# A change to a kernel

A Trainium2 kernel in raw Bass. Each change is traced through the code before it is run; then its result is given, and at the end why.

## The inputs

The reference program's inputs, by name, type and shape:

~~~text
x: float32 [32, 128, 128]
ctx_1024: float32 [32, 77, 128]
mask_Bx1xSxS2_ff1: float32 [32, 1, 128, 77]
L0_attn_Wq: float32 [128, 128]
L0_attn_Wk: float32 [128, 128]
L0_attn_Wv: float32 [128, 128]
L0_attn_Wo: float32 [128, 128]
L0_attn_gn_weight: float32 [128]
L0_attn_gn_bias: float32 [128]
L0_xattn_wq_w: float32 [128, 128]
L0_xattn_wq_b: float32 [128]
L0_xattn_wk_w: float32 [128, 128]
L0_xattn_wk_b: float32 [128]
L0_xattn_wv_w: float32 [128, 128]
L0_xattn_wv_b: float32 [128]
L0_xattn_wo_w: float32 [128, 128]
L0_xattn_wo_b: float32 [128]
L0_ffn_ln1_g: float32 [128]
L0_ffn_ln1_b: float32 [128]
L0_ffn_attn_w: float32 [128, 128]
L0_ffn_ln2_g: float32 [128]
L0_ffn_ln2_b: float32 [128]
L0_ffn_gate_w: float32 [8, 128]
L0_ffn_gate_proj: float32 [8, 512, 128]
L0_ffn_up_proj: float32 [8, 512, 128]
L0_ffn_down_proj: float32 [8, 128, 512]
L1_attn_W_write: float32 [128, 128]
L1_attn_W_read: float32 [128, 128]
L1_attn_decay: float32 []
L1_attn_log_alpha: float32 []
L1_xattn_Wq: float32 [128, 128]
L1_xattn_Wk: float32 [128, 128]
L1_xattn_Wv: float32 [128, 128]
L1_xattn_Wp: float32 [128, 128]
L1_xattn_bp: float32 [128]
L1_xattn_lq1: float32 [4]
L1_xattn_lk1: float32 [4]
L1_xattn_lq2: float32 [4]
L1_xattn_lk2: float32 [4]
L1_xattn_subln_w: float32 [8]
L1_ffn_Wg: float32 [8, 128]
L1_ffn_W1: float32 [8, 256, 128]
L1_ffn_W2: float32 [8, 128, 256]
L1_ffn_W3: float32 [8, 256, 128]
~~~

## The kernel

This version passes the check below. Parts that the changes do not touch are left out, as marked.

~~~python
import math
from contextlib import ExitStack
import concourse.bass as bass
import numpy as np
from concourse import mybir
F32 = mybir.dt.float32
ALU = mybir.AluOpType
ACT = mybir.ActivationFunctionType
AX = mybir.AxisListType
RMAX = bass.bass_isa.ReduceOp.max
P = 128
class Engines:
    ORDER = ("sync", "tensor", "vector", "scalar", "gpsimd")
    def __init__(self, nc, ctx):
        self.nc, self.ctx = nc, ctx
        self.queue = {e: [] for e in self.ORDER}
        self.progress, self.count, self.last = {}, {}, {}
    def sem(self, name):
        return self.ctx.enter_context(self.nc.semaphore(name))
    def stage(self, name):
        for e in self.ORDER[1:]:
            self.progress[e] = self.sem(f"{name}_{e}_done")
            self.count[e] = 0
    def do(self, engine, what, *waits, tell=True):
        step = [[w for w in waits if w is not None], what, None, 1]
        self.queue[engine].append(step)
        if not tell:
            return None
        self.count[engine] += 1
        step[2] = self.progress[engine]
        token = (self.progress[engine], self.count[engine])
        self.last[engine] = token
        return token
    def dma(self, engine, name, out, in_, *waits, **how):
        s = self.sem(f"{name}_landed")
        self.queue[engine].append([[w for w in waits if w is not None],
                                   lambda e: e.dma_start(out, in_, **how), s, 16])
        return (s, 16)
    def wait(self, engine, *waits):
        self.queue[engine].append([[w for w in waits if w is not None], None, None, 0])
    def join(self):
        ends = dict(self.last)
        for e in self.ORDER:
            self.wait(e, *[t for f, t in ends.items() if f != e])
    def emit(self, block):
        def body(name):
            def run(eng):
                seen = {}
                for waits, what, s, by in self.queue[name]:
                    for ws, value in waits:
                        if seen.get(id(ws), 0) < value:
                            eng.wait_ge(ws, value)
                            seen[id(ws)] = value
                    if what is not None:
                        ins = what(eng)
                        if s is not None:
                            ins.then_inc(s, by)
# ... lines 58 to 62 left out
def build(nc, D, out):
    NB, S, C = D["x_tok"].shape[1], D["x_T"].shape[2], D["x_T"].shape[0]
    SK = D["ctx_T"].shape[2]
    GB = 4
    NG = NB // GB
    GN = GB * S
    EPS = 1e-5
    NE0, I0 = D["gate_T"].shape[1], D["gate_T"].shape[2]
    NE1, I1 = D["w1_T"].shape[1], D["w1_T"].shape[2]
    CAP = NB * S // NE1
    NEG = 1e9
    with ExitStack() as ctx:
        def sb(name, shape, dt=F32, scope=ctx):
            return scope.enter_context(nc.sbuf_tensor(name, shape, dt))
        E = Engines(nc, ctx)
        do = E.do
        ps = ctx.enter_context(nc.psum_tensor("ps", [P, 8, 512], F32))
# ... lines 80 to 98 left out
        EW = max(2 * NE0 * I0 + NE0 * I0, 2 * NE1 * I1 + NE1 * I1)
        expert_w = sb("expert_w", [P, EW])
        PJ = {n: i for i, n in enumerate(PROJ)}
        CO = {n: i for i, n in enumerate(COLS)}
        W = lambda n: proj[:, PJ[n], :]
# ... lines 104 to 109 left out
        l_xT = [E.dma("sync", f"x_T{h}", x_T[:, h * 16:h * 16 + 16, :], D["x_T"][:, h * 16:h * 16 + 16, :])
                for h in range(2)]
        l_picks = E.dma("sync", "picks", picks[:, :], D["picks"])
        l_cols = E.dma("sync", "cols", cols[:, :], D["cols"])
        l_mats = E.dma("sync", "mats", mats[:, :, :], D["mats"])
        gate_pad = sb("gate_pad_sb", [P, D["gate_pad"].shape[1]])
        iota16 = sb("iota16", [P, P], mybir.dt.float16)
        a_scope = ExitStack()
        decay_T = sb("decay_T", [P, 8, S], scope=a_scope)
        l_decay = E.dma("sync", "decay", decay_T[:, :, :], D["decay"])
        l_xtok = E.dma("sync", "x_tok", x_tok[:, :, :], D["x_tok"])
        l_ctx = E.dma("sync", "ctx_T", ctx_T[:, :, :], D["ctx_T"])
        l_rows = E.dma("sync", "rows", rows[:, :, :], D["rows"])
        l_gate_pad = E.dma("sync", "gate_pad", gate_pad[:, :], D["gate_pad"])
        l_gates = E.dma("sync", "gates", gates[:, :, :], D["gates"])
        l_lams = E.dma("sync", "lams", lams[:, :, :], D["lams"])
        n0 = NE0 * I0
        gate_T = expert_w[:, 0:n0].rearrange("p (e i) -> p e i", e=NE0)
        up_T = expert_w[:, n0:2 * n0].rearrange("p (e i) -> p e i", e=NE0)
        down_T = expert_w[:, 2 * n0:3 * n0].rearrange("p (e k c) -> p e k c", e=NE0, c=C)
        l_moe0 = [E.dma("sync", "gate_T", gate_T, D["gate_T"]), E.dma("sync", "up_T", up_T, D["up_T"]),
                  E.dma("sync", "down_T", down_T, D["down_T"])]
        iotas = picks[:, 14:14 + P]
        tokens = picks[:, 14 + P:14 + P + NB // 2]
        expert_of = picks[:, 30 + P:38 + P]
        powers = picks[:, 38 + P:38 + P + 27]
        t_i16 = do("gpsimd", lambda e: e.tensor_copy(iota16[:, :], iotas), l_picks)
        t_half = do("gpsimd", lambda e: e.memset(minus_half[:, :], -0.5))
        t_pad = do("gpsimd", lambda e: e.memset(x_Tp[:, 0:8], 0.0))
        def keep_busy(bank, times, *waits, n=512):
            for _ in range(times):
                do("tensor", lambda e: e.matmul(ps[:, bank, 0:n], filler[:, 0:P], filler[:, 0:n],
                                                start=True, stop=True), t_filler, *waits, tell=False)
        def group(G):
            return slice(G * GB, (G + 1) * GB)
        def layer_stats(G, ready):
            t = ready
            for b in range(G * GB, (G + 1) * GB):
                t = do("vector", lambda e, b=b: e.bn_stats(stats[:, b, :], x_tok[:, b, :]), ready)
            for b in range(G * GB, (G + 1) * GB):
                t2 = do("vector", lambda e, b=b: e.bn_aggr(mv[:, b, :], stats[:, b, :]), t)
            g = group(G)
            t3 = do("gpsimd", lambda e: e.tensor_scalar(veps[:, g], mv[:, g, 1], EPS, None, ALU.add), t2)
            return do("gpsimd", lambda e: e.tensor_tensor(rstd[:, g], veps[:, g], minus_half[:, 0:GB], ALU.pow),
                      t3, t_half)
        def residual(G, summand, ready, times=1.0):
            g = group(G)
            t = do("vector", lambda e: e.scalar_tensor_tensor(x_tok[:, g, :], x_tok[:, g, :], times, summand,
                                                              ALU.mult, ALU.add), ready, l_xtok)
            return t, layer_stats(G, t)
        def normalize(G, ready, dst=None, *waits):
            dst = x_tok if dst is None else dst
            for i, b in enumerate(range(G * GB, (G + 1) * GB)):
                o = dst[:, b, :] if dst is x_tok else dst[:, i, :]
                t = do("vector", lambda e, b=b, o=o: e.tensor_scalar(
                    o, x_tok[:, b, :], mv[:, b, 0:1], rstd[:, b:b + 1], ALU.subtract, ALU.mult), ready, *waits)
            return t
        def turn(src, bank, *waits):
            for i in range(GB):
                t = do("tensor", lambda e, i=i, tile=src(i): e.transpose(ps[:, bank, i * S:(i + 1) * S], tile, ident),
                       *waits, l_mats, tell=i == GB - 1)
            return t
        def bank4(bank):
            return ps[:, bank, :].rearrange("p (b c) -> p b c", b=GB)
        def renew_xT(G, ready, bank, bank_free):
            t = turn(lambda i: x_tok[:, G * GB + i, :], bank, ready, bank_free)
            return do("scalar", lambda e: e.copy(x_T[:, group(G), :], bank4(bank)), t)
        def output():
            for G in range(NG):
                stores.append(E.dma("sync", f"out{G}", out[:, group(G), :], x_tok[:, group(G), :], x_done[G]))
        stores = []
        rows_d = nc.dram_tensor("choice_rows", (NB * S, C), F32, kind="Internal").ap()
        sums_d = nc.dram_tensor("choice_sums", (NB * S, C), F32, kind="Internal").ap()
        row_store, sum_store = [], []
        x_done = [l_xtok] * NG
        xT_done = [l_xT[G * GB // 16] for G in range(NG)]
        E.stage("retention")
        NH, HD = 8, C // 8
        kT = sb("ret_kT", [P, 2, GN], scope=a_scope)
        qB = sb("ret_qB", [P, 2, 2, GN], scope=a_scope)
        vB = sb("ret_v", [P, 2, GB, 4, 2, 32], scope=a_scope)
        t_zero = do("gpsimd", lambda e: e.memset(vB[:, :, :, :, :, :], 0.0))
        aT = sb("ret_aT", [P, 3, 2, 2, S], scope=a_scope)
        yT = sb("ret_yT", [P, NB, S], scope=a_scope)
        ystat = sb("ret_ystat", [P, NB, 6], scope=a_scope)
        ymv = sb("ret_ymv", [P, NB, 2], scope=a_scope)
        small = sb("ret_small", [P, 8, NB], scope=a_scope)
        free7 = None
        qkv_ready = [[None] * 3 for _ in range(NG)]
        qk_free = [None, None]
        y_free = [None, None]
        av_done = [None] * (2 * NB + 4)
        group_used = [None] * (NG + 1)
        def ret_project(G, which):
            nonlocal free7
            s = G % 2
            old = group_used[G - 2] if G >= 2 else None
            rhs = x_T[:, group(G), :]
            if which == 0:
                t = do("tensor", lambda e: e.matmul(ps[:, 7, :], W("ret_q"), rhs, start=True, stop=True),
                       free7, l_proj, xT_done[G])
                for j in range(2):
                    free7 = do("scalar", lambda e, j=j: e.activation(
                        qB[:, s, j, :], ps[:, 7, :], ACT.Copy, scale=picks[:, j:j + 1]), t, old, l_picks)
            elif which == 1:
                t = do("tensor", lambda e: e.matmul(ps[:, 7, :], W("ret_k"), rhs, start=True, stop=True), free7)
                free7 = do("scalar", lambda e: e.copy(kT[:, s, :], ps[:, 7, :]), t, old)
            else:
                for i in range(GB):
                    t = do("tensor", lambda e, i=i: e.matmul(ps[:, 7, i * S:(i + 1) * S], x_T[:, G * GB + i, :],
                                                             W("ret_v"), start=True, stop=True),
                           free7, tell=i == GB - 1)
                for i in range(GB):
                    flat = vB[:, s, i, :, :, :].rearrange("p g j c -> p g (j c)")
                    dst = bass.AP(tensor=flat.tensor, offset=flat.offset,
                                  ap=[list(flat.ap[0]), [64, 4], [48, 2], [1, HD]])
                    src = ps[:, 7, i * C:(i + 1) * C].rearrange("p (g j d) -> p g j d", g=4, d=HD)
                    free7 = do("scalar", lambda e, dst=dst, src=src: e.copy(dst, src), t, old, t_zero)
            qkv_ready[G][which] = free7
        def ret_scores(u):
            b, h = divmod(u, 2)
            G, i = divmod(b, GB)
            s = G % 2
            keep_busy(2 * h, 1, qk_free[h])
            for q in range(2):
                g = 2 * h + q
                t = do("tensor", lambda e, g=g: e.matmul(
                    ps[:, g, 0:2 * S].rearrange("p (j t) -> p j t", j=2),
                    kT[32 * g:32 * g + 32, s, i * S:(i + 1) * S],
                    qB[32 * g:32 * g + 32, s, :, i * S:(i + 1) * S], start=True, stop=True),
                    qk_free[h], *qkv_ready[G], tell=q == 1)
            a = aT[:, u % 3, :, :, :].rearrange("p g j t -> p g (j t)")
            m = decay_T[:, 4 * h:4 * h + 4, :].rearrange("p (g j) t -> p g (j t)", g=2)
            qk_free[h] = masked[u] = do("vector", lambda e: e.tensor_tensor(
                a, ps[:, 2 * h:2 * h + 2, 0:2 * S], m, ALU.mult), t, l_decay, av_done[u - 3] if u >= 3 else None)
        def ret_values(u):
            b, h = divmod(u, 2)
            G, i = divmod(b, GB)
            bank = 4 + G % 2
            for n in range(4):
                g, j = 2 * h + n // 2, n % 2
                t = do("tensor", lambda e, n=n, g=g, j=j: e.matmul(
                    ps[32 * g:32 * g + 32, bank, i * S:(i + 1) * S], vB[:, G % 2, i, g, j, :],
                    aT[:, u % 3, n // 2, j, :], start=j == 0, stop=j == 1),
                    masked[u], y_free[G % 2], tell=n == 3)
            av_done[u] = t
            if u % 8 == 7:
                group_used[G] = t
                y_free[G % 2] = y_copied[G] = do("scalar", lambda e: e.copy(yT[:, group(G), :], bank4(bank)), t)
        masked = [None] * (2 * NB)
        y_copied = [None] * NG
        free6 = None
        step = [None] * NG
        affine, pend = [None] * NG, [None] * NG
        mean_h, delta, dvar, v_h, y_scale, y_bias, tmp = [small[:, i, :] for i in range(7)]
        def ret_statistics(G):
            nonlocal free6
            for b in range(G * GB, (G + 1) * GB):
                t = do("vector", lambda e, b=b: e.bn_stats(ystat[:, b, :], yT[:, b, :]), y_copied[G])
            for b in range(G * GB, (G + 1) * GB):
                t2 = do("vector", lambda e, b=b: e.bn_aggr(ymv[:, b, :], ystat[:, b, :]), t)
            step[G] = do("tensor", lambda e: e.matmul(ps[:, 6, 0:GB], headavg, ymv[:, group(G), 0],
                                                      start=True, stop=True), t2, free6, l_mats)
        def ret_variance(G):
            nonlocal free6
            g = group(G)
            t = free6 = do("vector", lambda e: e.tensor_copy(mean_h[:, g], ps[:, 6, 0:GB]), step[G])
            t = do("vector", lambda e: e.tensor_tensor(delta[:, g], ymv[:, g, 0], mean_h[:, g], ALU.subtract), t)
            t = do("vector", lambda e: e.tensor_tensor(dvar[:, g], delta[:, g], delta[:, g], ALU.mult), t)
            t = do("vector", lambda e: e.tensor_tensor(dvar[:, g], dvar[:, g], ymv[:, g, 1], ALU.add), t)
            step[G] = do("tensor", lambda e: e.matmul(ps[:, 6, 0:GB], headavg, dvar[:, g], start=True, stop=True),
                         t, free6)
        def ret_rsqrt(G):
            nonlocal free6
            g = group(G)
            t = free6 = do("vector", lambda e: e.tensor_scalar(v_h[:, g], ps[:, 6, 0:GB], EPS, None, ALU.add), step[G])
            step[G] = do("gpsimd", lambda e: e.tensor_tensor(tmp[:, g], v_h[:, g], minus_half[:, 0:GB], ALU.pow),
                         t, t_half)
        def ret_affine(G):
            g = group(G)
            t = do("vector", lambda e: e.tensor_scalar(y_scale[:, g], tmp[:, g], col("gn_w"), None, ALU.mult),
                   step[G], l_cols)
            t = do("vector", lambda e: e.tensor_tensor(delta[:, g], mean_h[:, g], y_scale[:, g], ALU.mult), t)
            t = do("vector", lambda e: e.tensor_scalar(y_bias[:, g], delta[:, g], -1.0, col("gn_b"),
                                                       ALU.mult, ALU.add), t)
            for b in range(G * GB, (G + 1) * GB):
                affine[G] = do("scalar", lambda e, b=b: e.activation(
                    yT[:, b, :], yT[:, b, :], ACT.Identity, scale=y_scale[:, b:b + 1],
                    bias=y_bias[:, b:b + 1]), t)
        def ret_product(G):
            for i in range(GB):
                step[G] = do("tensor", lambda e, i=i: e.matmul(
                    ps[:, 6, i * S:(i + 1) * S], yT[:, G * GB + i, :], W("ret_o"), start=True, stop=True),
                    affine[G], free6, tell=i == GB - 1)
        def ret_residual(G):
            nonlocal free6
            free6, pend[G] = residual(G, bank4(6), step[G])
        def ret_normalize(G):
            x_done[G] = normalize(G, pend[G])
        def ret_renew(G):
            nonlocal free6
            free6 = xT_done[G] = renew_xT(G, x_done[G], 6, free6)
        after = {1: ret_statistics, 2: ret_variance, 3: ret_rsqrt, 4: ret_affine, 5: ret_product, 6: ret_residual,
                 8: ret_normalize, 8.5: ret_renew}
        keep_busy(0, 20)
        for w in range(3):
            ret_project(0, w)
        n_u = 2 * NB
        for u in range(n_u + 10):
            if u < n_u:
                ret_scores(u)
            if u % 8 in (1, 2, 3) and u // 8 + 1 < NG:
                ret_project(u // 8 + 1, u % 8 - 1)
            if 1 <= u <= n_u:
                ret_values(u - 1)
            for G in range(NG):
                for at in (u - 8 * (G + 1), u - 8 * (G + 1) + 0.5):
                    if at in after:
                        after[at](G)
        E.join()
        a_scope.close()
        def cross_attention(name, differential):
            scope = ExitStack()
            E.stage(name)
            NA = 2 if differential else 1
            NK = 4 * NA
            UH = 8
            VD = 8
            ND, NPB = 4, 6
            qT = sb(name + "_qT", [P, 2, GN], scope=scope)
            kB = sb(name + "_kB", [P, 2, NK, GB, SK], scope=scope)
            vX = sb(name + "_vX", [SK, 2, GB, 4, 4, 32], scope=scope)
            mS = sb(name + "_m", [P, ND, UH], scope=scope)
            dS = sb(name + "_d", [P, ND, UH, SK], scope=scope)
            pS = sb(name + "_p", [P, NPB, UH, SK], scope=scope)
            sums = sb(name + "_sums", [P, 2, NA, GB, 16], scope=scope)
            coef = sb(name + "_coef", [P, 4, UH], scope=scope)
            nS = sb(name + "_n", [P, 3, UH, SK], scope=scope)
            pT = sb(name + "_pT", [SK, 2, UH, S], scope=scope)
            cT = sb(name + "_cT", [P, 2, GN], scope=scope)
            if differential:
                cN = sb(name + "_cN", [P, 2, GN], scope=scope)
                sq = sb(name + "_sq", [P, 2, GN], scope=scope)
                rr = sb(name + "_rr", [P, 2, GN], scope=scope)
                lsq = sb(name + "_lsq", [P, 2, GB, C], scope=scope)
            else:
                tS = sb(name + "_t", [P, 2, UH, SK], scope=scope)
                rS = sb(name + "_r", [P, 3, UH, SK], scope=scope)
                mask = sb(name + "_mask", [P, NB, SK], scope=scope)
                l_mask = E.dma("sync", "mask", mask[:, :, :], D["mask"])
            t_zero = do("gpsimd", lambda e: e.memset(vX[:, :, :, :, :, :], 0.0))
            free7 = free6 = None
            ready = [[None] * 3 for _ in range(NG)]
            qk_free = [None, None]
            pt_free = None
            qk_last, av_last, c_done = [None] * NG, [None] * NG, [None] * NG
            NW = 2 * NB
            Q_FACTOR = 1.0 / (NEG * math.sqrt(8.0))
            FILL = 3
            n_u = NA * NW
            scored, soft, exp_done, p_used = [[None] * n_u for _ in range(4)]
            n_done, turned, pt_ready, av_done = [[None] * NW for _ in range(4)]
            cT_used, cN_used = [None, None], [None, None]
            pend = [None] * NG
            def before(tokens, i):
                return tokens[i] if i >= 0 else None
            def project(G, which):
                nonlocal free7
                s = G % 2
                old = before(qk_last, G - 2)
                if which == 0:
                    t = do("tensor", lambda e: e.matmul(ps[:, 7, :], W(name + "_q"), x_T[:, group(G), :],
                                                        start=True, stop=True), free7)
                    if differential:
                        free7 = do("scalar", lambda e: e.mul(qT[:, s, :], ps[:, 7, :], 0.5), t, old)
                    else:
                        free7 = do("scalar", lambda e: e.activation(
                            qT[:, s, :], ps[:, 7, :], ACT.Identity, scale=Q_FACTOR, bias=qbias[:, 0:1]),
                            t, old, t_qbias)
                elif which == 1:
                    kin = ctx_T[:, group(G), :]
                    kp = ps[:, 7, 0:GB * SK]
                    t = do("tensor", lambda e: e.matmul(kp, W(name + "_k"), kin, start=True, stop=True),
                           free7, l_ctx)
                    src = kp.rearrange("p (b k) -> p b k", b=GB)
                    for j in range(NK):
                        dst = kB[:, s, j, :, :]
                        pick = picks[:, (6 if differential else 2) + j:(7 if differential else 3) + j]
                        if differential:
                            free7 = do("scalar", lambda e, dst=dst, pick=pick: e.activation(
                                dst, src, ACT.Copy, scale=pick), t, old)
                        else:
                            bias = kbias[:, j:j + 1]
                            free7 = do("scalar", lambda e, dst=dst, pick=pick, bias=bias: e.activation(
                                dst, src, ACT.Identity, scale=pick, bias=bias), t, old, t_kbias)
                else:
                    for i in range(GB):
                        t = do("tensor", lambda e, i=i: e.matmul(
                            ps[0:SK, 7, i * C:(i + 1) * C], ctx_T[:, G * GB + i, :], W(name + "_v"),
                            start=True, stop=True), free7, l_ctx, tell=i == GB - 1)
                    old = before(av_last, G - 2)
                    for i in range(GB):
                        flat = vX[:, s, i, :, :, :].rearrange("p g j c -> p g (j c)")
                        dst = bass.AP(tensor=flat.tensor, offset=flat.offset,
                                      ap=[list(flat.ap[0]), [128, 4], [40, 4], [1, VD]])
                        src = ps[0:SK, 7, i * C:(i + 1) * C].rearrange("p (g j d) -> p g j d", g=4, d=VD)
                        free7 = do("scalar", lambda e, dst=dst, src=src: e.copy(dst, src), t, old, t_zero)
                ready[G][which] = free7
            def score_products(u):
                w, att = divmod(u, NA)
                b, half = divmod(w, 2)
                G, i = divmod(b, GB)
                s = G % 2
                bp = 2 * (u % 2)
                keep_busy(bp, FILL, qk_free[u % 2])
                for q in range(2):
                    g = 2 * half + q
                    t = do("tensor", lambda e, g=g, q=q: e.matmul(
                        ps[:, bp + q, 0:4 * SK].rearrange("p (j k) -> p j k", j=4),
                        qT[32 * g:32 * g + 32, s, i * S:(i + 1) * S],
                        kB[32 * g:32 * g + 32, s, 4 * att:4 * att + 4, i, :], start=True, stop=True),
                        qk_free[u % 2], *ready[G], tell=q == 1)
                scored[u] = t
                if half == 1 and i == GB - 1:
                    qk_last[G] = t
            def shifted_scores(u):
                b = u // NA // 2
                bp = 2 * (u % 2)
                t = scored[u]
                sc = ps[:, bp:bp + 2, 0:4 * SK].rearrange("p g (j k) -> p g j k", j=4)
                v = u % ND
                m = mS[:, v, :]
                if differential:
                    t2 = do("vector", lambda e: e.tensor_reduce(m, sc, AX.X, ALU.max), t)
                    mb = m.rearrange("p (g j k) -> p g j k", g=2, k=1).broadcast_to([P, 2, 4, SK])
                    soft[u] = qk_free[u % 2] = do("vector", lambda e: e.tensor_tensor(
                        dS[:, v, :, :].rearrange("p (g j) k -> p g j k", g=2), sc, mb, ALU.subtract),
                        t2, before(exp_done, u - ND))
                else:
                    mk = mask[:, b:b + 1, :].unsqueeze(1).broadcast_to([P, 2, 4, SK])
                    qk_free[u % 2] = t2 = do("vector", lambda e: e.tensor_tensor(
                        tS[:, u % 2, :, :].rearrange("p (g j) k -> p g j k", g=2), sc, mk, ALU.mult),
                        t, l_mask)
                    flat = tS[:, u % 2, :, :].rearrange("p h k -> p (h k)")
                    t3 = do("vector", lambda e: e.scalar_tensor_tensor(
                        rS[:, u % 3, :, :].rearrange("p h k -> p (h k)"), flat, 0.0, flat,
                        ALU.is_equal, ALU.subtract), t2, before(soft, u - 3))
                    t4 = do("vector", lambda e: e.tensor_reduce(m, rS[:, u % 3, :, :], AX.X, ALU.min), t3)
                    soft[u] = do("gpsimd", lambda e: e.tensor_tensor(
                        dS[:, v, :, :], rS[:, u % 3, :, :], m.unsqueeze(2).broadcast_to([P, UH, SK]),
                        ALU.subtract), t4, before(exp_done, u - ND))
            def exponentials(u):
                exp_done[u] = do("scalar", lambda e: e.activation(
                    pS[:, u % NPB, :, :], dS[:, u % ND, :, :], ACT.Exp, scale=1.0 if differential else -NEG),
                    soft[u], before(p_used, u - NPB))
            def normalizers(w):
                b, half = divmod(w, 2)
                G, i = divmod(b, GB)
                n = w % 3
                for att in range(NA):
                    u = w * NA + att
                    l = sums[:, G % 2, att, i, 8 * half:8 * half + 8]
                    ts = do("vector", lambda e, u=u, l=l: e.tensor_reduce(l, pS[:, u % NPB, :, :], AX.X, ALU.add),
                            exp_done[u], before(c_done, G - 2))
                c0, c1 = coef[:, w % 2, :], coef[:, 2 + w % 2, :]
                old = before(turned, w - 3)
                tr = do("vector", lambda e: e.reciprocal(c0, l), ts, before(n_done, w - 2))
                if not differential:
                    p0 = pS[:, w % NPB, :, :]
                    p_used[w] = n_done[w] = do("gpsimd", lambda e: e.tensor_tensor(
                        nS[:, n, :, :], p0, c0.unsqueeze(2).broadcast_to([P, UH, SK]), ALU.mult), tr, old)
                else:
                    p1, p2 = pS[:, (2 * w) % NPB, :, :], pS[:, (2 * w + 1) % NPB, :, :]
                    l1 = sums[:, G % 2, 0, i, 8 * half:8 * half + 8]
                    tc = do("vector", lambda e: e.scalar_tensor_tensor(c1, l1, neg_lam[:, 0:1], c0,
                                                                       ALU.mult, ALU.mult), tr, t_lam)
                    t = do("gpsimd", lambda e: e.tensor_tensor(
                        nS[:, n, :, :], p2, c1.unsqueeze(2).broadcast_to([P, UH, SK]), ALU.mult), tc, old)
                    t = do("gpsimd", lambda e: e.tensor_tensor(nS[:, n, :, :], nS[:, n, :, :], p1, ALU.add), t)
                    p_used[2 * w] = p_used[2 * w + 1] = n_done[w] = t
            def turn_p(w):
                nonlocal pt_free
                for h in range(UH):
                    t = do("tensor", lambda e, h=h: e.transpose(
                        ps[0:SK, 4 + h // 4, (h % 4) * S:(h % 4 + 1) * S], nS[:, w % 3, h, :], ident),
                        n_done[w], pt_free, tell=h == UH - 1)
                turned[w] = t
                pt_free = pt_ready[w] = do("scalar", lambda e: e.copy(
                    pT[:, w % 2, :, :].rearrange("p (g h) q -> p g (h q)", g=2), ps[0:SK, 4:6, :]),
                    t, before(av_done, w - 2))
            def values(w):
                nonlocal free6
                b, half = divmod(w, 2)
                G, i = divmod(b, GB)
                for n in range(UH):
                    g, j = 2 * half + n // 4, n % 4
                    t = do("tensor", lambda e, n=n, g=g, j=j: e.matmul(
                        ps[32 * g:32 * g + 32, 6, i * S:(i + 1) * S], vX[:, G % 2, i, g, j, :],
                        pT[:, w % 2, n, :], start=j == 0, stop=j == 3), pt_ready[w], free6, tell=n == UH - 1)
                av_done[w] = t
                if half == 1 and i == GB - 1:
                    av_last[G] = t
                    if not differential:
                        free6 = c_done[G] = do("scalar", lambda e: e.activation(
                            cT[:, G % 2, :], ps[:, 6, :], ACT.Identity, bias=col("xv_b")), t, cT_used[G % 2])
                        return
                    free6 = c_done[G] = do("scalar", lambda e: e.copy(cT[:, G % 2, :], ps[:, 6, :]),
                                           t, cT_used[G % 2])
                    s = G % 2
                    l1 = sums[:, s, 0, :, :].rearrange("p b h -> p (b h)").unsqueeze(2).broadcast_to(
                        [P, GB * 16, VD])
                    tl = do("vector", lambda e: e.scalar_tensor_tensor(
                        lsq[:, s, :, :].rearrange("p b (h d) -> p (b h) d", d=VD), l1, EPS, l1,
                        ALU.mult, ALU.mult), cN_used[s])
                    tq = do("scalar", lambda e: e.activation(sq[:, s, :], cT[:, s, :], ACT.Square),
                            c_done[G], cN_used[s])
                    c_done[G] = tq
                    lsq_done[G] = tl
            lsq_done = [None] * NG
            def rms(G):
                nonlocal free7
                s = G % 2
                t = do("tensor", lambda e: e.matmul(ps[:, 7, :], mean8, sq[:, s, :], start=True, stop=False),
                       c_done[G], free7, tell=False)
                for i in range(GB):
                    t = do("tensor", lambda e, i=i: e.matmul(
                        ps[:, 7, i * S:(i + 1) * S], lsq[:, s, i, :], ident, start=False, stop=i == GB - 1),
                        lsq_done[G], tell=i == GB - 1)
                free7 = t = do("scalar", lambda e: e.activation(rr[:, s, :], ps[:, 7, :], ACT.Ln), t, cN_used[s])
                rms_done[G] = do("scalar", lambda e: e.activation(rr[:, s, :], rr[:, s, :], ACT.Exp, scale=-0.5), t)
            rms_done = [None] * NG
            def scaled_context(G):
                s = G % 2
                c_done[G] = do("vector", lambda e: e.scalar_tensor_tensor(
                    cN[:, s, :], cT[:, s, :], sub_w[:, 0:1], rr[:, s, :], ALU.mult, ALU.mult), rms_done[G], t_sub, cN_used[s])
            def context_out(G):
                nonlocal free7
                s = G % 2
                src = cN if differential else cT
                for i in range(GB):
                    t = do("tensor", lambda e, i=i: e.matmul(
                        ps[:, 7, i * C:(i + 1) * C], src[:, s, i * S:(i + 1) * S], W(name + "_o"),
                        start=True, stop=True), c_done[G], free7, tell=i == GB - 1)
                cT_used[s] = cN_used[s] = out_done[G] = t
            def output_bias(G):
                b = rows[:, (1 if differential else 0):(2 if differential else 1), :].broadcast_to([P, GB, C])
                g = group(G)
                biased[G] = do("gpsimd", lambda e: e.tensor_tensor(x_tok[:, g, :], x_tok[:, g, :], b, ALU.add),
                               x_done[G], l_rows)
            def add_up(G):
                nonlocal free7
                E.wait("vector", biased[G])
                free7, pend[G] = residual(G, bank4(7), out_done[G])
            out_done, biased = [None] * NG, [None] * NG
            def finish(G):
                x_done[G] = normalize(G, pend[G])
            def renew(G):
                nonlocal free7
                free7 = xT_done[G] = renew_xT(G, x_done[G], 7, free7)
                if differential:
                    for what, to, done in (("rows", rows_d, row_store), ("sums", sums_d, sum_store)):
                        done.append(E.dma("sync", f"x1_{what}{G}", to[G * GN:(G + 1) * GN, :].rearrange(
                            "(b t) c -> t b c", b=GB), x_tok[:, group(G), :], x_done[G]))
            if differential:
                lam_init = 0.8 - 0.6 * math.exp(-0.3 * 4)
# ... lines 575 to 600 left out
            OUT = 7 if differential else 6
            LN, LT, LV = (1 if differential else 2), 3, 4
            for w in range(NW + per + 4):
                j, G = w % per, w // per
                if w < NW:
                    for u in range(w * NA, (w + 1) * NA):
                        shifted_scores(u)
                        exponentials(u)
                        if u + 1 < n_u:
                            score_products(u + 1)
                        if u % NA == 0 and LT <= w:
# ... lines 612 to 626 left out
                for g in range(max(0, G - 2), min(G, NG)):
                    at = w - (g + 1) * per
                    if differential and at == 5:
                        rms(g)
                    if differential and at == 6:
                        scaled_context(g)
                    if at == OUT:
                        context_out(g)
                    if at == OUT + 1:
                        add_up(g)
                    if at == OUT + 2:
                        finish(g)
                    if at == per + 3:
                        renew(g)
            E.join()
            scope.close()
        def moe_top2():
            scope = ExitStack()
            E.stage("moe")
            NT = 2 * NB + NE0
            NX = 4
            rows_d = nc.dram_tensor("moe_rows", (NB * S, C), F32, kind="Internal").ap()
            y_d = nc.dram_tensor("moe_y", (2 * NB * S, C), F32, kind="Internal").ap()
# ... lines 650 to 659 left out
            def stats_of(src, G, ready, *waits):
                for i in range(GB):
                    t = do("vector", lambda e, i=i, tile=src(i): e.bn_stats(stats[:, G * GB + i, :], tile), ready, *waits)
                for i in range(GB):
                    t2 = do("vector", lambda e, i=i: e.bn_aggr(mv[:, G * GB + i, :], stats[:, G * GB + i, :]), t)
                g = group(G)
                t3 = do("gpsimd", lambda e: e.tensor_scalar(veps[:, g], mv[:, g, 1], EPS, None, ALU.add), t2)
                return do("gpsimd", lambda e: e.tensor_tensor(rstd[:, g], veps[:, g], minus_half[:, 0:GB],
                                                              ALU.pow), t3, t_half)
            def normal(dst, src, G, ready, *waits):
                for i in range(GB):
                    b = G * GB + i
                    t = do("vector", lambda e, b=b, to=dst(i), tile=src(i): e.tensor_scalar(
                        to, tile, mv[:, b, 0:1], rstd[:, b:b + 1], ALU.subtract, ALU.mult), ready, *waits)
                return t
            turned1, turned2, n_done = [None] * NG, [None] * NG, [None] * NG
            def norm1(G):
                s = G % 2
                n_done[G] = normal(lambda i: n1[:, s, i, :], lambda i: x_tok[:, G * GB + i, :], G, l1_done[G],
                                   n1_used[s])
            def turn1(G):
                s = G % 2
                n1_used[s] = t = turn(lambda i: n1[:, s, i, :], s, n_done[G], free[s])
                free[s] = turned1[G] = do("scalar", lambda e: e.activation(
                    nT[:, s, :, :], bank4(s), ACT.Identity, scale=col("ln1_g"), bias=col("ln1_b")), t, nT_used[s])
            def product1(G):
                s = G % 2
                for i in range(GB):
                    t4 = do("tensor", lambda e, i=i: e.matmul(ps[:, 2 + s, i * C:(i + 1) * C], nT[:, s, i, :],
                                                              W("attn_w"), start=True, stop=True),
                            turned1[G], free[2 + s], tell=i == GB - 1)
                nT_used[s] = t4
            def sum1(G):
                s = G % 2
                g = group(G)
                t4 = nT_used[s]
                h_done[G] = t5 = do("vector", lambda e: e.tensor_tensor(
                    hB[:, G % 3, :, :], bank4(2 + s), x_tok[:, g, :], ALU.add), t4)
                free[2 + s] = xh_done[G] = do("vector", lambda e: e.scalar_tensor_tensor(
                    x_tok[:, g, :], x_tok[:, g, :], 2.0, bank4(2 + s), ALU.mult, ALU.add), t5)
                l2_done[G] = stats_of(lambda i: hB[:, G % 3, i, :], G, h_done[G])
            def norm2(G):
                n_done[G] = t = normal(lambda i: n2[:, G % 3, i, :], lambda i: hB[:, G % 3, i, :], G, l2_done[G],
                                       row_store[G - 3] if G >= 3 else None, turned2[G - 3] if G >= 3 else None)
                row_store[G] = E.dma("sync", f"rows{G}", rows_d[G * GN:(G + 1) * GN, :].rearrange(
                    "(b t) c -> t b c", b=GB), n2[:, G % 3, :, :], t)
            def turn2(G):
                s = G % 2
                t = turned2[G] = turn(lambda i: n2[:, G % 3, i, :], 4 + s, n_done[G], free[4 + s])
                free[4 + s] = tT_ready[s] = do("scalar", lambda e: e.activation(
                    tT[:, s, :], ps[:, 4 + s, :], ACT.Identity, scale=col("ln2_g"), bias=col("ln2_b")), t, tT_used[s])
            def logits_of(G):
                s = G % 2
                for i in range(GB):
                    t = do("tensor", lambda e, i=i: e.matmul(
                        ps[:, 6, (G * GB + i) * 8:(G * GB + i) * 8 + 8], tT[:, s, i * S:(i + 1) * S],
                        gates[:, 0, :], start=True, stop=True), tT_ready[s], l_gates, tell=i == GB - 1)
                tT_used[s] = t
                return t
            tT_ready = [None] * 2
            l1_done[0] = stats_of(lambda i: x_tok[:, i, :], 0, x_done[0])
            for k in range(NG + 2):
                if k < NG:
# ... lines 723 to 731 left out
                if k + 1 < NG:
                    l1_done[k + 1] = stats_of(lambda i: x_tok[:, (k + 1) * GB + i, :], k + 1, x_done[k + 1])
                if 1 <= k <= NG:
                    sum1(k - 1)
# ... lines 736 to 766 left out
            def first_max(src, onehot, top, a):
                a = v(lambda e: e.tensor_reduce(top, src, AX.X, ALU.max), a)
                a = v(lambda e: e.tensor_tensor(tmp0, src, over_e(top), ALU.is_lt), a)
                a = v(lambda e: e.scalar_tensor_tensor(tmp1, tmp0, 100.0, eio, ALU.mult, ALU.add), a, l_picks)
                a = v(lambda e: e.tensor_reduce(hi[:, 0, :], tmp1, AX.X, ALU.min), a)
                return v(lambda e: e.tensor_tensor(onehot, eio, over_e(hi[:, 0, :]), ALU.is_equal), a)
# ... lines 773 to 826 left out
            HB = NB // 2
# ... lines 828 to 867 left out
            KC = I0 // P
# ... lines 869 to 871 left out
            xT_ready, h_ready, hT_ready, xT_used, hT_used, xg_used, gS_used = [
                [None] * NT for _ in range(7)]
            at = {}
            def before(tokens, i):
                return tokens[i] if i >= 0 else None
            gather_sem = [E.sem(f"gathered{i}") for i in range(NX)]
            scatter_sem = [E.sem(f"scattered{i}") for i in range(NX)]
            def gather(j):
                i = j % NX
                E.queue["gpsimd"].append([
                    [w for w in (t_src, before(xg_used, j - NX), *(row_store if j == 0 else ())) if w],
                    lambda e: e.indirect_dma_start(
                        out=xg[:, i, :], out_offset=None, in_=rows_d,
                        in_offset=bass.IndirectOffsetOnAxis(ap=src_i[:, j:j + 1], axis=0)),
                    gather_sem[i], 16])
                got[j] = (gather_sem[i], 16 * (j // NX + 1))
            def tile_turn(j):
                i = j % NX
                xg_used[j] = t = do("tensor", lambda e: e.transpose(ps[:, 6, 0:P], xg[:, i, :], ident),
                                    got[j], bfree[6])
                bfree[6] = xT_ready[j] = do("scalar", lambda e: e.activation(
                    xgT[:, i, :], ps[:, 6, 0:P], ACT.Identity, scale=col("ln2_g"), bias=col("ln2_b")),
                    t, before(xT_used, j - NX))
            def tile_offset(j):
                def load(e):
                    at[j] = e.value_load(exp_i[0:1, j:j + 1], min_val=0, max_val=(NE0 - 1) * I0)
                E.queue["tensor"].append([[t_exp], load, None, 0])
            def tile_gate_up(j):
                bg, bu = (0, 1) if j % 2 == 0 else (2, 3)
                i = j % NX
                tg = do("tensor", lambda e: e.matmul(ps[:, bg, :], xgT[:, i, :], gate_f[:, bass.ds(at[j], I0)],
                                                     start=True, stop=True), xT_ready[j], bfree[bg])
                xT_used[j] = tu = do("tensor", lambda e: e.matmul(
                    ps[:, bu, :], xgT[:, i, :], up_f[:, bass.ds(at[j], I0)], start=True, stop=True), bfree[bu])
                bfree[bg] = t = do("scalar", lambda e: e.activation(gS[:, j % 2, :], ps[:, bg, :], ACT.Silu),
                                   tg, before(h_ready, j - 2))
                bfree[bu] = h_ready[j] = do("vector", lambda e: e.tensor_tensor(
                    hS[:, j % 2, :], gS[:, j % 2, :], ps[:, bu, :], ALU.mult), t, tu, before(hT_used, j - 2))
            def tile_turn_h(j):
                for k in range(KC):
                    t = do("tensor", lambda e, k=k: e.transpose(
                        ps[:, 4 + j % 2, k * P:(k + 1) * P], hS[:, j % 2, k * P:(k + 1) * P], ident),
                        h_ready[j], bfree[4 + j % 2], tell=k == KC - 1)
                hT_used[j] = t
                bfree[4 + j % 2] = hT_ready[j] = do("scalar", lambda e: e.copy(hT[:, j % 2, :], ps[:, 4 + j % 2, :]),
                                                    t, before(yready, j - 2))
            def tile_down(j):
                for k in range(KC):
                    t = do("tensor", lambda e, k=k: e.matmul(
                        ps[:, 7, 0:C], hT[:, j % 2, k * P:(k + 1) * P],
                        down_f[:, k * P:n0 - (KC - 1 - k) * P][:, bass.ds(at[j], C)],
                        start=k == 0, stop=k == KC - 1), hT_ready[j], bfree[7], tell=k == KC - 1)
                yready[j] = t
# ... lines 925 to 954 left out
            for G in range(NG + 2):
# ... lines 956 to 967 left out
                if 1 <= G <= NG:
                    x_done[G - 1] = normalize(G - 1, fin[G - 1])
                if G >= 2:
                    g = G - 2
                    xT_done[g] = bfree[g % 2] = renew_xT(g, x_done[g], g % 2, bfree[g % 2])
            E.join()
            scope.close()
        def memory():
# ... lines 976 to 1002 left out
            for G in range(NG + 2):
# ... lines 1004 to 1027 left out
                if G >= 2:
                    g = G - 2
                    x_done[g] = normalize(g, pend[g])
            for g in range(NG):
                xT_done[g] = free[6 + g % 2] = renew_xT(g, x_done[g], 6 + g % 2, free[6 + g % 2])
            E.join()
            scope.close()
            return w1, w3, w2, l_moe1
        def expert_choice(w1, w3, w2, l_moe1):
            scope = ExitStack()
            E.stage("choice")
            JR = P // NE1
            TW = NB * S // JR
            BJ = TW // S
            K = 26
            TILES = CAP // P
            LO, HI = 32, CAP // 32
            FAR = 3.0e38
# ... lines 1046 to 1146 left out
            HB = NB // 2
            EH = 4
# ... lines 1149 to 1172 left out
            A, B_, C_, D_ = [inv[:, i, :, :].rearrange("p q i -> p (q i)") for i in range(4)]
# ... lines 1174 to 1190 left out
            NC = I1 // P
            NXG, NY = 4, 2
# ... lines 1193 to 1204 left out
            def before(tokens, i):
                return tokens[i] if i >= 0 else None
            def gather(x):
                for i in range(TILES):
                    n = x * TILES + i
                    E.queue["gpsimd"].append([
                        [w for w in (t_idx, before(xT_read, x - NXG), *(row_store if x == 0 else ())) if w],
                        lambda e, n=n, i=i: e.indirect_dma_start(
                            out=xg[:, x % NXG, i, :], out_offset=None, in_=rows_d,
                            in_offset=bass.IndirectOffsetOnAxis(ap=idx_i[:, n:n + 1], axis=0)),
                        gather_sem[x % NXG], 16])
                got[x] = (gather_sem[x % NXG], all_tiles * (x // NXG + 1))
            def turn_x(x):
                for i in range(TILES):
                    t = pe(lambda e, i=i: e.transpose(ps[:, 4, i * P:(i + 1) * P], xg[:, x % NXG, i, :], ident),
                           got[x], bfree[4])
                xT_read[x] = t
                bfree[4] = xT_ready[x] = do("scalar", lambda e: e.copy(xgT[:, x, :], ps[:, 4, :]), t)
            def slot_scores(x):
                for i in range(TILES):
                    n = (x * TILES + i) * NE1
                    t = pe(lambda e, i=i, n=n: e.matmul(ps[:, 5, n:n + NE1], xgT[:, x, i * P:(i + 1) * P],
                                                        gates[:, 1, :], start=True, stop=True), xT_ready[x], bfree[5])
                src = ps[:, 5, x * TILES * NE1:(x + 1) * TILES * NE1].rearrange("p (i e) -> p i e", e=NE1)
                bfree[5] = weighted[x] = do("scalar", lambda e: e.activation(
                    wS[:, x, :], src[:, :, x], ACT.Exp, bias=edge[:, x:x + 1]), t)
# ... lines 1231 to 1278 left out
            for G in range(NG + 1):
# ... lines 1280 to 1283 left out
                if G >= 1:
                    g = G - 1
                    x_done[g] = normalize(g, fin[g])
            scope.close()
        cross_attention("x0", False)
# ... lines 1289 to 1296 left out
PROJ = ["ret_q", "ret_k", "ret_v", "ret_o", "x0_q", "x0_k", "x0_v", "x0_o", "attn_w",
        "w_write", "w_read", "x1_q", "x1_k", "x1_v", "x1_o"]
COLS = ["gn_w", "gn_b", "xq_b", "xk_b", "ln1_g", "ln1_b", "ln2_g", "ln2_b", "subln_w", "decay", "log_alpha", "xv_b"]
# ... lines 1300 to 1316 left out
def kernel(**inputs):
# ... lines 1318 to 1320 left out
    B, S, C = i["x"].shape
# ... lines 1322 to 1331 left out
    cols = [i["L0_attn_gn_weight"], i["L0_attn_gn_bias"], i["L0_xattn_wq_b"], i["L0_xattn_wk_b"],
            i["L0_ffn_ln1_g"], i["L0_ffn_ln1_b"], i["L0_ffn_ln2_g"], i["L0_ffn_ln2_b"],
            np.tile(i["L1_xattn_subln_w"], 16), rep(i["L1_attn_decay"])[:, 0], rep(i["L1_attn_log_alpha"])[:, 0],
# ... lines 1335 to 1351 left out
    for name, a in data.items():
        a = np.ascontiguousarray(a)
        arrays[name] = a
        D[name] = nc.dram_tensor(name, a.shape, mybir.dt.from_np(a.dtype), kind="ExternalInput").ap()
    out = nc.dram_tensor("out", (S, B, C), F32, kind="ExternalOutput").ap()
# ... lines 1357 to 1360 left out
~~~

## The check

Each version is built for the chip and then run in the instruction-level simulator with its race detector on. The run must end, and the outputs must be finite and agree with the reference within bounds. A version can fail by a data race, a semaphore race, a deadlock, NaN or inf, wrong values, a read of memory that it has not written, or a refusal by the build. The simulator fills memory that was never written with NaN and refuses most reads of bytes that still belong to an earlier tile.

## Change 1, to the kernel above

~~~diff
--- before.py
+++ after.py
@@ -309,13 +309,13 @@
         def ret_renew(G):
             nonlocal free6
             free6 = xT_done[G] = renew_xT(G, x_done[G], 6, free6)
-        after = {1: ret_statistics, 2: ret_variance, 3: ret_rsqrt, 4: ret_affine, 5: ret_product, 6: ret_residual,
-                 8: ret_normalize, 8.5: ret_renew}
+        after = {1: ret_statistics, 3: ret_variance, 4: ret_rsqrt, 5: ret_affine, 7: ret_product, 8: ret_residual,
+                 10: ret_normalize, 12: ret_renew}
         keep_busy(0, 20)
         for w in range(3):
             ret_project(0, w)
         n_u = 2 * NB
-        for u in range(n_u + 10):
+        for u in range(n_u + 13):
             if u < n_u:
                 ret_scores(u)
             if u % 8 in (1, 2, 3) and u // 8 + 1 < NG:
@@ -323,9 +323,8 @@
             if 1 <= u <= n_u:
                 ret_values(u - 1)
             for G in range(NG):
-                for at in (u - 8 * (G + 1), u - 8 * (G + 1) + 0.5):
-                    if at in after:
-                        after[at](G)
+                if u - 8 * (G + 1) in after:
+                    after[u - 8 * (G + 1)](G)
         E.join()
         a_scope.close()
         def cross_attention(name, differential):
~~~

### Trace

1. Diff, in order.
- The `after` table keeps `ret_statistics` at 1 and moves `ret_variance` 2→3, `ret_rsqrt` 3→4, `ret_affine` 4→5, `ret_product` 5→7, `ret_residual` 6→8, `ret_normalize` 8→10 and `ret_renew` 8.5→12. It touches PSUM bank 6, `free6`, `small`, `yT`, `x_tok`, `x_T`.
- The loop bound goes from `n_u + 10` to `n_u + 13`.
- The half-step lookup is replaced by one lookup of `u - 8 * (G + 1)`, still with G ascending.

2. Sizes. `tokens` spans columns `14 + P` to `14 + P + NB // 2`, and `expert_of` begins at `30 + P`, which points to NB = 32. Then NG = 8 and n_u = 64. Does the last group finish? G = 7 reaches offset 12 at u = 64 + 12 = 76, and `range(77)` includes it. No stage is dropped.

3. Overlap of groups. Group G at offset k coincides with group G+1 at offset k - 8. Previously the renewal of G ran at offset 8, with G+1 at 0, before G+1 touched bank 6. For G = 0 and G = 1 now:
- u=15: `ret_product(0)`. u=16: `ret_residual(0)`.
- u=17: `ret_statistics(1)`. u=18: `ret_normalize(0)`.
- u=19: `ret_variance(1)`. u=20: `ret_renew(0)`, then `ret_rsqrt(1)`.

4. Is the matmul of `ret_statistics(1)` at u=17 safe against the residual's read? `free6, pend[G] = residual(...)` gives `free6` the token of the vector read of bank 6, and the matmul waits on `free6`. Closed.

5. u=19, `ret_variance(1)`. First `t = free6 = ... tensor_copy(mean_h[:, g], ps[:, 6, 0:GB])` drains the first product. Then `step[G] = do("tensor", ... matmul(ps[:, 6, 0:GB], headavg, dvar...` writes bank 6 columns 0:4 again. After this, `free6` still names the earlier `mean_h` copy. The new variance is unread, and its reader is `ret_rsqrt(1)`.

6. u=20, G ascending. `ret_renew(0)` calls `renew_xT(G, x_done[G], 6, free6)`. Its `turn` issues four transposes into `ps[:, 6, i*128:(i+1)*128]`, waiting on `x_done[0]`, the `mean_h` copy of group 1 and `l_mats`. Does any of those cover the read of the variance? `x_done[0]` is the vector normalization from u=18, and the `mean_h` copy is from u=19 before the second matmul. Neither covers it. The i=0 transpose covers columns 0:4.

7. The reader is queued after that: `ret_rsqrt(1)` issues the vector op `tensor_scalar(v_h[:, g], ps[:, 6, 0:GB], EPS, ...)` with `step[1]`, the token of the variance matmul. That token is reached before the transposes, so the read does not wait for them either.

8. Could other waits order the pair by chance? The tensor queue after the variance matmul holds `keep_busy`, `ret_scores(20)` waiting on `masked[18]` through `qk_free[0]`, and `ret_values(19)` waiting on `masked[19]`; both come before the variance's vector work. Then come the transposes. The vector queue holds `masked[20]`, waiting on `scores(20)`, then the rsqrt read. Nothing makes the tensor queue wait for the rsqrt read, and nothing makes that read wait for the transposes. The renewal's scalar copy also reads bank 6, waiting only on the transposes, unordered with the vector read. The Trainium skill's PSUM page says that two engines on one bank and quadrant at once collide and that software must guard by bank.

9. A middle trip, G = 3: renewal at u = 44; `ret_rsqrt(4)` at 8·5 + 4 = 44, with its variance matmul at 43. Same conflict. The last trip, G = 7 at u = 76, has no successor and is clean.

10. Does `ret_product(1)` at u=23 overwrite the renewed bank before the scalar copy? `free6` has become the rsqrt read, but the product waits on `affine[1]`. That scalar op is queued after the renewal's copy and shares its counting semaphore, so reaching its count includes the copy. Closed.

11. Is `x_T` overwritten while still read? `ret_project(0, ...)` reads came before the loop on the tensor queue, and the renewal's copy waits on later transposes there. The Trainium skill says matmuls complete in program order. `small` and `yT` are indexed by group, so the longer lifetime causes no reuse. Closed.

12. Weighing. The bank-6 conflict between the renewal of G and the rsqrt read of G+1 occurs for seven pairs and has no ordering on any schedule. Depending on timing the variance read could also be transposed `x_tok` data, giving wrong values or NaN from `pow`, but the unordered access at u=20 comes first. The forecast is a data race on PSUM bank 6.

Verdict before the run: it fails with a data race (chance of passing: 3 in 100).

### Result

The version failed with a data race.

~~~text
PsumBankConflict: PSUM bank conflict (core 0): DVE READ(ps) and the earlier PE WRITE(ps) both use PSUM bank 6, partitions 0-31, and nothing orders them: the earlier instruction is PE instruction #199 and engine DVE is only synchronized with PE instructions through #191.
Prior Instruction I-432 :  PE Matmult out=[dt.float32@ps_set+3456:[[4096, 128], [1, 128]]] in=[dt.float32@mats_sb_set:[[1152, 128], [1, 128]], dt.float32@x_tok_sb_set+384:[[4096, 128], [1, 128]]] start_tensor_calc=True stop_tensor_calc=True is_transpose=True tile_size=(128, 128) tile_position=(0, 0)  update:S[retention_tensor_done]++1
Current Instruction I-9958 : DVE TensorScalarPtr out=[dt.float32@ret_small_set+100:[[256, 128], [1, 4]]] in=[dt.float32@ps_set+3072:[[4096, 128], [1, 4]], 0.00001] op0=AluOpType.add reverse0=False op1=AluOpType.bypass reverse1=False apply_transpose=False is_tensor_scalar_addr=False is_scalar_tensor_tensor=False is_tensor_tensor_scan=False negate_second_output=False  update:S[retention_vector_done]++1
~~~

## Trying a fix

Steps 6 and 7 found this. The message's Matmult I-432, PE instruction #199, is the first transpose of `ret_renew(0)`; I-9958 is the read in `ret_rsqrt(1)`, synchronized through #191 only. Visiting the younger group first queues that read first, and its token becomes the transposes' `free6`.

~~~diff
--- before.py
+++ after.py
@@ -323,5 +323,5 @@
             if 1 <= u <= n_u:
                 ret_values(u - 1)
-            for G in range(NG):
+            for G in reversed(range(NG)):
                 if u - 8 * (G + 1) in after:
                     after[u - 8 * (G + 1)](G)
~~~

Offsets that meet on one trip differ by 8, so only 4 with 12 changes order. The transposes then wait for the rsqrt read, and `ret_product(G+1)` at offset 7 waits for the renewal's copy through `free6`. At offsets 1 to 3 the older group only normalizes, leaving bank 6 alone. The bound still reaches u = 76 and no space is added. The remaining risk is a fault that the first one hid. Chance of passing: 95 in 100.

The patched version passed the check.

The run confirms the cause and the order; it was not a run on a chip. "the first transpose of `ret_renew(0)`" is false: `ps_set+3456` is bank 6, column 384, so I-432 is the fourth, i=3.

The patch cures the fault, adding only the needed wait. It gives up ascending order within a trip and overlap of the transposes with the rsqrt read. Key 13 with bound `n_u + 14` is another place to mend.

## Why change 1 failed

A token that says a bank is free holds only until the bank is written again. `ret_variance` sets `free6` and then writes bank 6, so only the token of `ret_rsqrt` frees it. Before the change, the renewal at 8.5 fell before the next group's `ret_statistics`, when no result lay unread in the bank.

A chip is exposed too (not run): the PSUM skill page reports an error and wrong data for overlapping TensorE write and VectorE read in one bank and quadrant. The code also lets the i=0 transpose overwrite the unread variance.

The trace in hindsight. The forecast was right, by the real cause. Steps 5 to 7 decided it. Step 8's search for an accidental order is borne out: the newest PE work known to DVE comes before the transposes.

Recounted: 76 for the last renewal, 44 for the middle pair, and seven pairs all hold. The wrong values or NaN named as a consequence in step 12 were not what the run reported; the patched version lacks that exposure because its renewal's transposes wait for the read of the variance. No deciding step needed a left-out line.

To carry over. When a software-pipeline table is respaced, list which stages of neighbouring groups fall between a PSUM bank's write and its read. A shared "bank free" token set before the bank's latest write does not protect the unread result of that write from a new user inserted there.
